# A change to a kernel

A Trainium2 kernel in raw Bass. Each change is traced through the code before it is run; then its result is given, and at the end why.

## The inputs

From the reference program:

~~~python
kernel_name = 'mk_conv_seq_d2_conv_nchw512_594d44'
~~~

The reference program's inputs, by name, type and shape:

~~~text
x: float32 [8, 512, 32, 32]
L0_conv_w_qkv: float32 [1536, 512]
L0_conv_w_proj: float32 [512, 512]
L0_conv_gamma: float32 [512]
L0_conv_beta: float32 [512]
L1_conv_norm_w: float32 [512]
L1_conv_norm_b: float32 [512]
L1_conv_qkv_w: float32 [1536, 512]
L1_conv_qkv_b: float32 [1536]
L1_conv_proj_w: float32 [512, 512]
L1_conv_proj_b: float32 [512]
~~~

## The kernel

This version passes the check below. Parts that the changes do not touch are left out, as marked.

~~~python
import math
from contextlib import ExitStack
import concourse.bass as bass
from concourse import mybir
F32 = mybir.dt.float32
F16 = mybir.dt.float16
ALU = mybir.AluOpType
ACT = mybir.ActivationFunctionType
AX = mybir.AxisListType
P = 128
HALF = 64
COLS = 512
EPS = 1e-5
WEIGHT_SCALE = 16.0
SHIFT_UNIT = 1024.0
HEADROOM = 256.0
class Tally:
    def __init__(self, sem, lead, first, per, tail, batches):
        self.sem, self.lead, self.first, self.per, self.tail = sem, lead, first, per, tail
        self.batches = batches
        self.start = [0]
        for n in range(len(per)):
            self.start.append(self.start[-1] + lead[n] + first[n] + (batches - 1) * per[n] + tail[n])
    def value(self, layer, when, n):
        base = self.start[layer]
        if isinstance(when, str) and when == "lead":
            return base + n
        base += self.lead[layer] + n
        if isinstance(when, str) and when == "tail":
            return base + self.first[layer] + (self.batches - 1) * self.per[layer]
        if isinstance(when, int) and when == 0:
            return base
        return base + self.first[layer] - self.per[layer] + when * self.per[layer]
SLOTS = 32
QK_SLOTS = range(1, 13)
TURN_SLOTS = {12: 0, 13: 1}
NORM_SLOT = 13
QUEUE_FIRST = 14
V_LAST = 26
PROJ_LAST = 30
MAX_FIRST = 15
SHIFT_A_CHAIN, SHIFT_B_CHAIN = 23, 31
PV_OFFSETS = {1: 0, 3: 1, 5: 2, 6: 3}
NEXT_X_PAIR, NEXT_X_SLOT = 2, 27
STATS_SLOT, VAR_SLOT, FACTOR_SLOT = 2, 14, 17
APPLY_SLOTS = {18: 0, 20: 1, 22: 2, 24: 3}
GPSIMD_SHARE = (0, 2)
def max_order():
    a = [(0, k) for k in range(16)]
    b = [(1, k) for k in range(16)]
    return a + b[:2] + [(0, None)] + b[2:] + [(1, None)]
def max_slots():
    found = {t: [] for t in range(SLOTS)}
    n = 0
    for t in range(MAX_FIRST, 24):
        found[t] += [n, n + 1]
        n += 2
    found[24] += [n]
    n += 1
    for t in range(24, 31):
        found[t] += [n, n + 1]
        n += 2
    found[31] += [n]
    return found
def spread(costs, first, last):
    total, done, n, out = sum(costs), 0.0, 0, {}
    for t in range(first, last + 1):
        k = n
        while n < len(costs) and done < total * (t + 1 - first) / (last + 1 - first) - 1e-9:
            done += costs[n]
            n += 1
        out[t] = (k, n)
    assert n == len(costs)
    return out
# ... lines 75 to 78 left out
):
    NB, C, N = x.shape
    CT = C // P
    PAIRS = C // P
    HEADS = 2 * PAIRS
    MT = N // P
    NH = N // COLS
    QT = COLS // P
    WCOLS = 4 * C
    BSLOTS = PAIRS * SLOTS
    UNITS = 2 * NH * PAIRS
    RING = 4
    GROUP = 64
    EXP_SCALE = float(HALF) ** -0.5 / WEIGHT_SCALE ** 2
    VW = 136
    VL = 72
    SHIFT_BONUS = math.log(HEADROOM) / EXP_SCALE / SHIFT_UNIT
    assert (CT, PAIRS, MT, NH, 2 * NH * MT) == (4, 4, 8, 2, SLOTS)
    MAX_ORDER, MAX_SLOTS = max_order(), max_slots()
    N_MAX = len(MAX_ORDER)
    def step_items(layer, first, p):
        items = [("qk", p, k) for k in range(4)]
        if p or not first:
            items += [("turn", (p - 1) % PAIRS, 0), ("turn", (p - 1) % PAIRS, 1)]
        if layer == 0 and not first and p in (1, 2):
            items += [("norm", p - 1, 0)]
        items += [("v", p, 0), ("v", p, 1)]
        if p == 0 and not first:
            items += [("proj", ot, nh) for ot in range(CT) for nh in range(NH)]
        return items
# ... lines 109 to 115 left out
        first = isinstance(when, int) and when == 0
        return [it for p in range(PAIRS) for it in step_items(layer, first, p)]
    KINDS = ("lead", 0, 1, "tail")
    ORDER = [{k: items_of(layer, k) for k in KINDS} for layer in range(2)]
    INDEX = [{k: {it: n for n, it in enumerate(ORDER[layer][k])} for k in KINDS} for layer in range(2)]
    HIGHS = [{k: {it: n for n, it in enumerate(i for i in ORDER[layer][k] if i[0] != "norm")} for k in KINDS}
             for layer in range(2)]
    assert all(len(ORDER[layer][k]) % 2 == 0 for layer in range(2) for k in KINDS)
    def kind(when):
        return when if isinstance(when, str) else (0 if isinstance(when, int) and when == 0 else 1)
    def index(layer, when, item):
        return INDEX[layer][kind(when)][item]
    def high_index(layer, when, item):
        return HIGHS[layer][kind(when)][item]
    def queue_slots(first, p):
        items = [("v", p, 0), ("v", p, 1)]
        last = V_LAST
        if p == 0 and not first:
            items += [("proj", ot, nh) for ot in range(CT) for nh in range(NH)]
            last = PROJ_LAST
        flat = [(it, k) for it in items for k in range(4 * 3 * CT if it[0] == "v" else 3 * CT)]
        found = {}
        for t, (k0, k1) in spread([1.0 if it[0] == "v" else 4.0 for it, _ in flat], QUEUE_FIRST, last).items():
            parts = {}
            for it, k in flat[k0:k1]:
                parts.setdefault(it, []).append(k)
            found[t] = [(it, ks[0], ks[-1] + 1) for it, ks in parts.items()]
        return found
    def evictions(first, p):
        found = {t: [] for t in range(SLOTS)}
        for k in range(4):
            found[QK_SLOTS[3 * k + 2] + 1].append(("qk", p, k))
        if p or not first:
            for t, half in TURN_SLOTS.items():
                found[t + 1].append(("turn", (p - 1) % PAIRS, half))
        for t, parts in queue_slots(first, p).items():
            for it, _, k1 in parts:
                if k1 == (4 * 3 * CT if it[0] == "v" else 3 * CT):
                    found[t + 1].append(it)
        return found
    with ExitStack() as ctx:
        def sb(name, shape, dt):
            return ctx.enter_context(nc.sbuf_tensor(name, shape, dt))
        def bank(name):
            return ctx.enter_context(nc.psum_tensor(name, [P, COLS], F32))
        def both(n):
            return list(n) if isinstance(n, (list, tuple)) else [n, n]
        def tally(name, lead, per, first=None, tail=0):
            return Tally(ctx.enter_context(nc.semaphore(name)), both(lead), both(per if first is None else first),
                         both(per), both(tail), NB)
        y_dram = nc.dram_tensor("y_scratch", (NB, C, N), F32, kind="Internal").ap()
# ... lines 167 to 190 left out
        maxes = sb("maxes", [P, 2, 2 * MT], F32)
        row_max = sb("row_max", [P, 2, MT], F32)
# ... lines 193 to 211 left out
        const_ready = ctx.enter_context(nc.semaphore("const_ready"))
        const_step = ctx.enter_context(nc.semaphore("const_step"))
        params_in = ctx.enter_context(nc.semaphore("params_in"))
        params_ready = ctx.enter_context(nc.semaphore("params_ready"))
        def lens(table, k):
            return [len(table[layer][k]) for layer in range(2)]
# ... lines 218 to 225 left out
        g_free = tally("g_free", lens(ORDER, "lead"), lens(ORDER, 1), lens(ORDER, 0), lens(ORDER, "tail"))
        g_high = tally("g_high", lens(HIGHS, "lead"), lens(HIGHS, 1), lens(HIGHS, 0), lens(HIGHS, "tail"))
        q_copied = tally("q_copied", 32, 32 * PAIRS)
        k_copied = tally("k_copied", 32, 32 * PAIRS)
        max_made = tally("max_made", N_MAX, PAIRS * N_MAX)
        max_read = tally("max_read", N_MAX, PAIRS * N_MAX)
        max_joined = tally("max_joined", 2, HEADS)
        shift_ready = tally("shift_ready", 2, HEADS)
        shift_placed = [tally("shift_placed0", 16, 16 * PAIRS), tally("shift_placed1", 0, 16 * PAIRS, tail=16)]
        s_made = tally("s_made", 0, BSLOTS)
        p_made = tally("p_made", 0, BSLOTS)
        SHARE_V = [k for k in range(MT // 2) if k not in GPSIMD_SHARE]
# ... lines 238 to 243 left out
        ADDS = [CT, CT * NH]
# ... lines 245 to 253 left out
        def own(h):
            return slice(h * HALF, (h + 1) * HALF)
        def other_row(h):
            return HALF if h == 0 else 0
        def at(t, layer, when, n):
            return t.value(layer, when, n)
        def bank_of(layer, when, item):
            return g_bank[index(layer, when, item) % 2]
        def rest_wait(eng, layer, when, j):
            u, k = j // (MT // 2), j % (MT // 2)
            if k in GPSIMD_SHARE:
                eng.wait_ge(rest_g.sem, at(rest_g, layer, when, u * len(GPSIMD_SHARE) + GPSIMD_SHARE.index(k) + 1))
            else:
                eng.wait_ge(rest_v.sem, at(rest_v, layer, when, u * len(SHARE_V) + SHARE_V.index(k) + 1))
        def rest_of_exp(eng, layer, when, j, tally_of):
            u, mt = (2 * j) // MT, (2 * j) % MT
            eng.wait_ge(p_made.sem, at(p_made, layer, when, 2 * j + 2))
            eng.tensor_tensor(p_lo[:, u % 2, mt:mt + 2, :], p_f32[:, j % RING, :, :], p_hi[:, u % 2, mt:mt + 2, :],
                              ALU.subtract).then_inc(tally_of.sem, 1)
        @block.sync
        def _(sp):
            def copy_q(layer, when, p, st):
                sp.wait_ge(g_high.sem, at(g_high, layer, when, high_index(layer, when, ("qk", p, 1)) + 1))
                for h in range(2):
                    sp.dma_start(qa[own(1 - h), st, h, :], qa[own(h), st, h, :]).then_inc(q_copied.sem, 16)
            def copy_k(layer, when, p, st):
                sp.wait_ge(g_high.sem, at(g_high, layer, when, high_index(layer, when, ("qk", p, 3)) + 1))
                for h in range(2):
                    sp.dma_start(kb[own(h), st, h, :], ka[own(h), st, h, :]).then_inc(k_copied.sem, 16)
            def place_shift(layer, when, n, st, h):
                sp.wait_ge(max_read.sem, at(max_read, layer, when, n))
                r = other_row(h)
                sp.dma_start(qb[r:r + 1, st, h, :].rearrange("o (a n) -> o a n", a=MT), shift_rows[:, h, :])\
                    .then_inc(shift_placed[h].sem, 16)
            def load_x(source, which):
                for kt in range(CT):
                    sp.dma_start(x_in[:, kt, :], source[which, kt * P:(kt + 1) * P, :].rearrange("b p n -> p (b n)"))\
                        .then_inc(x_loaded.sem, 16)
            def store_y(layer, when, target, which):
                for ot in range(CT):
                    sp.wait_ge(res_added.sem, at(res_added, layer, when, (ot + 1) * ADDS[layer] // CT))
                    sp.dma_start(target[which, ot * P:(ot + 1) * P, :].rearrange("b p n -> p (b n)"), yb[:, ot, :])\
                        .then_inc(y_stored.sem, 16)
            SHIFT_A_READ = MAX_ORDER.index((0, None)) + 1
            def batch(layer, b, here, before, following, source, target):
                first = kind(b) == 0
                sp.wait_ge(x_low.sem, at(x_low, layer, b, 0))
                load_x(source, following)
                for p in range(PAIRS):
                    st = (p + 1) % 2
                    place_shift(layer, b, p * N_MAX, p % 2, 1)
                    copy_q(layer, b, p, st)
                    copy_k(layer, b, p, st)
                    place_shift(layer, b, p * N_MAX + SHIFT_A_READ, st, 0)
                    if p == (2, 1)[layer] and not first:
                        store_y(layer, b, target, before)
                    if p == PAIRS - 1:
                        if layer or not first:
                            sp.wait_ge(res_added.sem, at(res_added, layer, b, 0 if first else ADDS[layer]))
                        for ot in range(CT):
                            sp.dma_start(x_res[:, ot, :],
                                         source[here, ot * P:(ot + 1) * P, :].rearrange("b p n -> p (b n)"))\
                                .then_inc(res_loaded.sem, 16)
            sp.dma_start(biases[:, 1, 0:3 * CT], qkv_b1).then_inc(params_in, 16)
            sp.dma_start(biases[:, 1, 3 * CT:4 * CT], proj_b1).then_inc(params_in, 16)
            for n, a in enumerate((gamma0, beta0, norm_w1, norm_b1)):
                sp.dma_start(affine[:, n, :], a).then_inc(params_in, 16)
            for layer in range(2):
# ... lines 322 to 325 left out
                    sp.wait_ge(y_stored.sem, at(y_stored, layer, "lead", 0))
                    sp.wait_ge(norm_ready.sem, at(norm_ready, layer, "lead", 0))
                    sp.wait_ge(x_low.sem, at(x_low, layer, "lead", 0))
                for kt in range(CT):
                    if kt >= 2:
                        sp.wait_ge(w_low.sem, at(w_low, layer, "lead", kt - 1))
# ... lines 332 to 334 left out
                        load_x(source, slice(0, 1))
                copy_q(layer, "lead", -1, 0)
                copy_k(layer, "lead", -1, 0)
                place_shift(layer, "lead", SHIFT_A_READ, 0, 0)
                batch(layer, 0, slice(0, 1), None, slice(1, 2), source, target)
                with sp.Fori(1, NB) as b:
                    batch(layer, b, bass.ds(b, 1), bass.ds(b - 1, 1), bass.ds((b + 1) % NB, 1), source, target)
                place_shift(layer, "tail", 0, 0, 1)
                store_y(layer, "tail", target, slice(NB - 1, NB))
            sp.wait_ge(y_stored.sem, y_stored.start[2])
            for t in (q_copied, k_copied, *shift_placed):
# ... lines 346 to 349 left out
            def step(ins):
                steps[0] += 1
                ins.then_inc(const_step, 1)
                pool.wait_ge(const_step, steps[0])
# ... lines 354 to 370 left out
            def power(layer, when, which):
                pool.wait_ge(var_ready.sem, at(var_ready, layer, when, which + 1))
                pool.tensor_tensor(rstd[:, :], var[:, :], minus_half[:, :], ALU.pow).then_inc(rstd_ready.sem, 1)
            def batch(layer, b):
                for j in range(BSLOTS // 2):
                    if layer == 0 and kind(b) and j in (1 * SLOTS // 2 + 8, 2 * SLOTS // 2 + 8):
                        power(layer, b, j // (SLOTS // 2) - 1)
                    if j % (MT // 2) in GPSIMD_SHARE:
                        rest_of_exp(pool, layer, b, j, rest_g)
# ... lines 380 to 387 left out
        def _(pe):
            def claim(layer, when, item):
                n = index(layer, when, item)
                if layer or kind(when) != "lead" or n >= 2:
                    pe.wait_ge(g_free.sem, at(g_free, layer, when, n - 1))
# ... lines 393 to 408 left out
            def proj_terms(ot, nh):
# ... lines 410 to 415 left out
                return terms
            def products(layer, when, item, k0=0, k1=None, p1=0):
                what, a, n = item
                g = bank_of(layer, when, item)
                if what == "v":
                    terms = [t for j in range(4) for t in v_terms(p1, 4 * n + j)]
                    areas = [g[:, j * P:(j + 1) * P] for j in range(4)]
                else:
                    terms = qk_terms(p1, n) if what == "qk" else proj_terms(a, n)
                    areas = [g[:, :]]
                run = len(terms) // len(areas)
                k1 = len(terms) if k1 is None else k1
                if k0 == 0:
                    claim(layer, when, item)
                for k in range(k0, k1):
                    last = pe.matmul(areas[k // run], *terms[k], start=(k % run == 0), stop=(k % run == run - 1))
                if k1 == len(terms):
                    last.then_inc(g_made.sem, 1)
            def max_use(layer, when, p, n, st):
                h, k = MAX_ORDER[n]
                if layer or kind(when) != "lead" or n >= 2:
                    pe.wait_ge(max_read.sem, at(max_read, layer, when, p * N_MAX + n - 1))
                m = m_bank[n % 2]
                if k is None:
                    pe.wait_ge(shift_ready.sem, at(shift_ready, layer, when, 2 * p + h + 1))
                    pe.transpose(m[0:MT, 0:HALF].bitcast(F16), shift[:, h, :], ident16[:, :]).then_inc(max_made.sem, 1)
                else:
                    nt, mh = k // 2, k % 2
                    pe.matmul(m[:, :], qa[:, st, h, nt * P:(nt + 1) * P], ka[:, st, h, mh * COLS:(mh + 1) * COLS],
                              start=True, stop=True).then_inc(max_made.sem, 1)
            def turn_output(layer, when, p, half):
                item = ("turn", p, half)
                claim(layer, when, item)
                pe.wait_ge(o_read.sem, at(o_read, layer, when, 0 if p == PAIRS - 1 else 4 * (p + 1)))
                g = bank_of(layer, when, item)
                for j in range(QT):
                    last = pe.transpose(g[:, j * P:(j + 1) * P], o_pair[:, half * QT + j, :], ident[:, :])
                last.then_inc(g_made.sem, 1)
            def average(layer, when, which):
                claim(layer, when, ("norm", which, 0))
                pe.wait_ge(stats_ready.sem, at(stats_ready, layer, when, which + 1))
                pe.matmul(bank_of(layer, when, ("norm", which, 0))[:, 0:2 * CT], group_mean[:, :], gs[:, :],
                          start=True, stop=True).then_inc(g_made.sem, 1)
            def scores(layer, b, T):
                p, h, nh, mt = T // SLOTS, (T % SLOTS) // (NH * MT), (T // MT) % NH, T % MT
                st = p % 2
                s = s_bank[T % 2]
                if layer or kind(b) != 0 or T >= 2:
                    pe.wait_ge(p_made.sem, at(p_made, layer, b, T - 1))
                if T % (NH * MT) == 0:
                    pe.wait_ge(shift_placed[h].sem, at(shift_placed[h], layer, b, 16 * (p + h)))
                if T % SLOTS == 0:
                    pe.wait_ge(k_copied.sem, at(k_copied, layer, b, 32 * p))
                keys, queries = slice(mt * P, (mt + 1) * P), slice(nh * COLS, (nh + 1) * COLS)
                pe.matmul(s[:, :], ka[:, st, h, keys], qa[:, st, h, queries], start=True, stop=False)
                pe.matmul(s[:, :], kb[:, st, h, keys], qb[:, st, h, queries], start=False, stop=True)\
                    .then_inc(s_made.sem, 1)
            def weighted_sum(layer, when, u, k):
                h, st, buf = (u // 2) % 2, (u // 4) % 2, u % 2
                o = o_bank[buf]
                if k == 0:
# ... lines 477 to 481 left out
                    if u % 4 == 0:
                        pe.wait_ge(g_free.sem, at(g_free, layer, when, index(layer, when, ("v", u // 4 - 1, 1)) + 1 if u else 0))
                for mt in range(MT):
                    hi = p_hi[:, buf, mt, k * P:(k + 1) * P]
# ... lines 486 to 491 left out
                if k == QT - 1:
                    last.then_inc(o_made.sem, 1)
            def batch(layer, b):
                first = kind(b) == 0
                for p in range(PAIRS):
                    st1, p1 = (p + 1) % 2, (p + 1) % PAIRS
                    queue = queue_slots(first, p)
                    for t in range(SLOTS):
                        T = p * SLOTS + t
                        scores(layer, b, T)
                        if t == MAX_FIRST:
                            pe.wait_ge(q_copied.sem, at(q_copied, layer, b, 32 * (p + 1)))
                            pe.wait_ge(g_free.sem, at(g_free, layer, b, index(layer, b, ("qk", p, 3)) + 1))
                        for n in MAX_SLOTS[t]:
                            max_use(layer, b, p, n, st1)
                        if t in QK_SLOTS:
                            if p == PAIRS - 1 and t == QK_SLOTS[0]:
                                pe.wait_ge(x_low.sem, at(x_low, layer, b, CT))
                            n = t - QK_SLOTS[0]
                            products(layer, b, ("qk", p, n // 3), 4 * (n % 3), 4 * (n % 3) + 4, p1)
                        if t in TURN_SLOTS and (p or not first):
                            turn_output(layer, b, (p - 1) % PAIRS, TURN_SLOTS[t])
                        if t == NORM_SLOT and layer == 0 and not first and p in (1, 2):
                            average(layer, b, p - 1)
                        for item, k0, k1 in queue.get(t, []):
                            products(layer, b, item, k0, k1, p1)
                        u = T // MT - 1
                        if T % MT in PV_OFFSETS and (u >= 0 or not first):
                            weighted_sum(layer, b, u, PV_OFFSETS[T % MT])
            pe.wait_ge(const_ready, 1)
            for layer in range(2):
                pe.wait_ge(w_low.sem, at(w_low, layer, "lead", CT))
                pe.wait_ge(x_low.sem, at(x_low, layer, "lead", CT))
                for item in ORDER[layer]["lead"]:
                    products(layer, "lead", item)
                pe.wait_ge(q_copied.sem, at(q_copied, layer, "lead", 32))
                for n in range(N_MAX):
                    max_use(layer, "lead", 0, n, 0)
                batch(layer, 0)
                with pe.Fori(1, NB) as b:
                    batch(layer, b)
                for k in range(QT):
                    weighted_sum(layer, "tail", -1, k)
                for half in range(2):
                    turn_output(layer, "tail", PAIRS - 1, half)
                pe.wait_ge(g_free.sem, at(g_free, layer, "tail", index(layer, "tail", ("turn", PAIRS - 1, 1)) + 1))
                for ot in range(CT):
                    for nh in range(NH):
# ... lines 540 to 544 left out
        def _(act):
            def high(layer, when, item, p1, st):
                what, a, n = item
                act.wait_ge(g_made.sem, at(g_made, layer, when, index(layer, when, item) + 1))
                g = bank_of(layer, when, item)
                cols = slice((n % 2) * COLS, (n % 2 + 1) * COLS)
                if what == "qk":
                    c = (n // 2) * CT + p1
                    for h in range(2):
                        last = act.activation((qa, ka)[n // 2][own(h), st, h, cols], g[own(h), :], ACT.Identity,
                                              bias=biases[own(h), layer, c:c + 1])
                elif what == "v":
                    last = act.activation(v[:, st, 4 * n:4 * n + 4, :, 0:HALF],
                                          g[:, :].rearrange("p (m h d) -> p m h d", m=4, h=2), ACT.Copy)
                elif what == "turn":
                    last = act.activation(o_hi[:, a, cols], g[:, :], ACT.Identity,
                                          bias=biases[:, layer, 2 * CT + a:2 * CT + a + 1])
                else:
                    last = act.activation(yb[:, a, cols], g[:, :], ACT.Identity,
                                          bias=biases[:, layer, 3 * CT + a:3 * CT + a + 1],
                                          scale=1.0 / WEIGHT_SCALE ** 2)
                last.then_inc(g_high.sem, 1)
            def x_split(layer, when, kt):
                if layer == 0:
                    act.wait_ge(x_loaded.sem, at(x_loaded, layer, when, 16 * CT))
                else:
                    act.wait_ge(x_normed.sem, at(x_normed, layer, when, kt + 1))
                act.activation(x_hi[:, kt, :], x_in[:, kt, :], ACT.Copy).then_inc(x_high.sem, 1)
            def apply_norm(layer, when, ot):
                if ot == 0:
                    act.wait_ge(norm_ready.sem, at(norm_ready, layer, when, 1))
                act.activation(yb[:, ot, :], yb[:, ot, :], ACT.Identity, bias=norm_b[:, ot:ot + 1],
                               scale=norm_a[:, ot:ot + 1]).then_inc(y_scaled.sem, 1)
            def exps(layer, b, T):
                u, j = T // MT, T // 2
                act.wait_ge(s_made.sem, at(s_made, layer, b, T + 1))
                if T % MT == 0 and (layer or kind(b) != 0 or u >= 2):
                    act.wait_ge(o_made.sem, at(o_made, layer, b, u - 1))
                if T % 2 == 0 and not (kind(b) == 0 and layer == 0 and j < RING):
                    rest_wait(act, layer, b, j - RING)
                s = s_bank[T % 2]
                act.activation(p_f32[:, j % RING, T % 2, :], s[:, :], ACT.Exp, scale=EXP_SCALE)
                act.activation(p_hi[:, u % 2, T % MT, :], s[:, :], ACT.Exp, scale=EXP_SCALE).then_inc(p_made.sem, 1)
            def batch(layer, b):
                first = kind(b) == 0
                for p in range(PAIRS):
                    evict = evictions(first, p)
                    for t in range(SLOTS):
                        T = p * SLOTS + t
                        for item in evict[t]:
                            if item == ("proj", 0, 0):
                                act.wait_ge(y_stored.sem, at(y_stored, layer, b, 0))
                            high(layer, b, item, (p + 1) % PAIRS, (p + 1) % 2)
                        if p == NEXT_X_PAIR and NEXT_X_SLOT <= t < NEXT_X_SLOT + CT:
                            if t == NEXT_X_SLOT:
                                act.wait_ge(g_made.sem, at(g_made, layer, b, index(layer, b, ("v", p, 1)) + 1))
                            x_split(layer, b, t - NEXT_X_SLOT)
                        if layer == 0 and p == 1 and not first and t in APPLY_SLOTS:
                            apply_norm(layer, b, APPLY_SLOTS[t])
                        exps(layer, b, T)
# ... lines 605 to 608 left out
                    act.wait_ge(g_made.sem, at(g_made, layer, "lead", 0))
                for kt in range(CT):
                    act.wait_ge(w_loaded[kt].sem, at(w_loaded[kt], layer, "lead", 32))
# ... lines 612 to 619 left out
                act.wait_ge(y_stored.sem, at(y_stored, layer, "tail", 0))
# ... lines 621 to 626 left out
        def _(dve):
            def low(layer, when, item, p1, st):
                what, a, n = item
                dve.wait_ge(g_high.sem, at(g_high, layer, when, high_index(layer, when, item) + 1))
                g = bank_of(layer, when, item)
                cols = slice((n % 2) * COLS, (n % 2 + 1) * COLS)
                if what == "qk":
                    c = (n // 2) * CT + p1
                    upper, lower = ((qa, qb), (ka, ka))[n // 2]
                    for h in range(2):
                        rows = own(h) if n < 2 else own(1 - h)
                        last = dve.scalar_tensor_tensor(out=lower[rows, st, h, cols], in0=g[own(h), :],
                                                        scalar=biases[own(h), layer, c:c + 1],
                                                        in1=upper[own(h), st, h, cols], op0=ALU.add, op1=ALU.subtract)
                elif what == "v":
                    last = dve.tensor_tensor(v[:, st, 4 * n:4 * n + 4, :, VL:VL + HALF],
                                             g[:, :].rearrange("p (m h d) -> p m h d", m=4, h=2),
                                             v[:, st, 4 * n:4 * n + 4, :, 0:HALF], ALU.subtract)
                elif what == "turn":
                    last = dve.scalar_tensor_tensor(out=o_lo[:, a, cols], in0=g[:, :],
                                                    scalar=biases[:, layer, 2 * CT + a:2 * CT + a + 1],
                                                    in1=o_hi[:, a, cols], op0=ALU.add, op1=ALU.subtract)
                elif layer == 0:
                    last = dve.bn_stats(bn[:, a, n, :], yb[:, a, cols])
                else:
                    if a == 0 and n == 0:
                        dve.wait_ge(res_loaded.sem, at(res_loaded, layer, when, 0))
                    dve.tensor_tensor(yb[:, a, cols], yb[:, a, cols], x_res[:, a, cols], ALU.add)\
                        .then_inc(res_added.sem, 1)
                    last = dve.engine_nop()
                last.then_inc(g_free.sem, 1)
            def max_read_out(layer, when, p, n):
                h, k = MAX_ORDER[n]
                dve.wait_ge(max_made.sem, at(max_made, layer, when, p * N_MAX + n + 1))
                m = m_bank[n % 2]
                if k is None:
                    dve.tensor_copy(shift_rows[:, h, :], m[0:MT, 0:HALF].bitcast(F16)).then_inc(max_read.sem, 1)
                else:
                    dve.tensor_reduce(maxes[:, h, k:k + 1], m[:, :], AX.X, ALU.max).then_inc(max_read.sem, 1)
            def make_shift(layer, when, p, n, h):
                dve.wait_ge(max_read.sem, at(max_read, layer, when, p * N_MAX + n))
                halves = maxes[:, h, :].rearrange("p (a b) -> p a b", b=2)
                dve.tensor_tensor(row_max[:, h, :], halves[:, :, 0], halves[:, :, 1], ALU.max).then_inc(max_joined.sem, 1)
                dve.wait_ge(max_joined.sem, at(max_joined, layer, when, 2 * p + h + 1))
                dve.tensor_scalar(shift[:, h, :], row_max[:, h, :], -1.0 / SHIFT_UNIT, SHIFT_BONUS, ALU.mult, ALU.add)\
                    .then_inc(shift_ready.sem, 1)
            def divide(layer, when, u):
                h, nh = (u // 2) % 2, u % 2
                dve.wait_ge(o_made.sem, at(o_made, layer, when, u + 1))
                if u % 4 == 0 and u:
                    dve.wait_ge(g_made.sem, at(g_made, layer, when, index(layer, when, ("turn", u // 4 - 1, 1)) + 1))
                if u == 0 and kind(when) != 0:
                    dve.wait_ge(g_made.sem, at(g_made, layer, when, index(layer, when, ("turn", PAIRS - 1, 1)) + 1))
                o = o_bank[u % 2][:, 0:QT * (HALF + 1)].rearrange("p (q d) -> p q d", d=HALF + 1)
                dve.reciprocal(recip[:, u % 2, :], o[:, :, HALF]).then_inc(o_recip.sem, 1)
                dve.wait_ge(o_recip.sem, at(o_recip, layer, when, u + 1))
                dve.tensor_tensor(o_pair[:, nh * QT:(nh + 1) * QT, own(h)], o[:, :, 0:HALF],
                                  recip[:, u % 2, :].unsqueeze(2).to_broadcast([P, QT, HALF]), ALU.mult)\
                    .then_inc(o_read.sem, 1)
            def x_normalise(layer, when, kt, which):
                dve.wait_ge(x_loaded.sem, at(x_loaded, layer, when, 16 * CT))
                dve.tensor_scalar(x_in[:, kt, :], x_in[:, kt, :], next_a[:, which, kt:kt + 1].rearrange("p b o -> p (b o)"),
                                  next_b[:, which, kt:kt + 1].rearrange("p b o -> p (b o)"), ALU.mult, ALU.add)\
                    .then_inc(x_normed.sem, 1)
            def x_rest(layer, when, kt):
                dve.wait_ge(x_high.sem, at(x_high, layer, when, kt + 1))
                dve.tensor_tensor(x_lo[:, kt, :], x_in[:, kt, :], x_hi[:, kt, :], ALU.subtract).then_inc(x_low.sem, 1)
            class Norm:
                def __init__(self, layer, when):
                    self.layer, self.when, self.n = layer, when, 0
                def link(self, ins):
                    self.n += 1
                    ins.then_inc(links.sem, 1)
                    dve.wait_ge(links.sem, at(links, self.layer, self.when, self.n))
                def moments(self, which):
                    layer, when = self.layer, self.when
                    if which == 0:
                        dve.wait_ge(g_free.sem, at(g_free, layer, when, index(layer, when, ("proj", CT - 1, NH - 1)) + 1))
                    dve.memset(tmp[:, :], 0.0)
                    for ot in range(CT):
                        last = dve.bn_aggr(mv[:, ot, :], bn[:, ot, :, :].rearrange("p a s -> p (a s)"))
                    self.link(last)
                    dve.tensor_copy(gs[:, 0:CT], mv[:, :, 0])
                    self.link(dve.tensor_tensor(tmp[:, :], mv[:, :, 0], mv[:, :, 0], ALU.mult))
                    dve.tensor_tensor(gs[:, CT:2 * CT], tmp[:, :], mv[:, :, 1], ALU.add).then_inc(stats_ready.sem, 1)
# ... lines 712 to 721 left out
                def factors(self, which, place):
                    a_out, b_out = (norm_a[:, :], norm_b[:, :]) if which == 0 else \
                        (next_a[:, place, :].rearrange("p b o -> p (b o)"), next_b[:, place, :].rearrange("p b o -> p (b o)"))
                    dve.wait_ge(rstd_ready.sem, at(rstd_ready, self.layer, self.when, which + 1))
                    self.link(dve.tensor_tensor(a_out, rstd[:, :], affine[:, 2 * which, :], ALU.mult))
                    self.link(dve.tensor_tensor(tmp[:, :], gm[:, 0:CT], a_out, ALU.mult))
                    dve.tensor_tensor(b_out, affine[:, 2 * which + 1, :], tmp[:, :], ALU.subtract).then_inc(norm_ready.sem, 1)
# ... lines 729 to 739 left out
            def batch(layer, b, before, following):
                first = kind(b) == 0
                norm = Norm(layer, b)
                for p in range(PAIRS):
                    evict = evictions(first, p)
                    for t in range(SLOTS):
                        T = p * SLOTS + t
                        if t == 0:
                            max_read_out(layer, b, p - 1, N_MAX - 1)
                        if t == SHIFT_A_CHAIN:
                            make_shift(layer, b, p, 16, 0)
                        if t == SHIFT_B_CHAIN:
                            make_shift(layer, b, p, N_MAX - 1, 1)
                        for n in MAX_SLOTS[t]:
                            if n < N_MAX - 1:
                                max_read_out(layer, b, p, n)
                        j = T // 2 - 1
                        if T % 2 == 0 and (j >= 0 or not first) and j % (MT // 2) in SHARE_V:
                            rest_of_exp(dve, layer, b, j, rest_v)
                        if T % MT == 0 and (T >= 2 * MT or not first):
                            divide(layer, b, T // MT - 2)
                        for item in evict[t]:
                            low(layer, b, item, (p + 1) % PAIRS, (p + 1) % 2)
                        T_x = T - NEXT_X_PAIR * SLOTS - NEXT_X_SLOT
                        if layer == 1 and -1 <= T_x < CT - 1:
                            x_normalise(layer, b, T_x + 1, following)
                        if 1 <= T_x < CT + 1:
                            x_rest(layer, b, T_x - 1)
                        if layer == 0 and not first and p in (1, 2):
                            if t == STATS_SLOT:
                                norm.moments(p - 1)
                            if t == VAR_SLOT:
                                norm.variance(p - 1)
                            if t == FACTOR_SLOT:
                                norm.factors(p - 1, before)
                            if p == 1 and t - 1 in APPLY_SLOTS:
                                norm.add(APPLY_SLOTS[t - 1])
                assert norm.n == (0 if first else links.per[layer]), norm.n
# ... lines 778 to 783 left out
            for layer in range(2):
                for kt in range(CT):
                    dve.wait_ge(w_high.sem, at(w_high, layer, "lead", kt + 1))
# ... lines 787 to 792 left out
                    x_rest(layer, "lead", kt)
                for item in ORDER[layer]["lead"]:
                    low(layer, "lead", item, 0, 0)
                for n in range(N_MAX - 1):
                    if n == 16:
                        make_shift(layer, "lead", 0, 16, 0)
                    max_read_out(layer, "lead", 0, n)
                make_shift(layer, "lead", 0, N_MAX - 1, 1)
                batch(layer, 0, None, slice(1, 2))
                with dve.Fori(1, NB) as b:
                    batch(layer, b, bass.ds(b - 1, 1), bass.ds((b + 1) % NB, 1))
                max_read_out(layer, "tail", -1, N_MAX - 1)
                if (MT // 2 - 1) in SHARE_V:
                    rest_of_exp(dve, layer, "tail", -1, rest_v)
                divide(layer, "tail", -2)
# ... lines 808 to 820 left out
_INS = ["x", "L0_conv_w_qkv", "L0_conv_w_proj", "L0_conv_gamma", "L0_conv_beta", "L1_conv_norm_w", "L1_conv_norm_b",
        "L1_conv_qkv_w", "L1_conv_qkv_b", "L1_conv_proj_w", "L1_conv_proj_b"]
_TURNED = {"L0_conv_w_qkv", "L0_conv_w_proj", "L1_conv_qkv_w", "L1_conv_proj_w"}
def kernel(**inputs):
# ... lines 825 to 830 left out
    for name in _INS:
# ... lines 832 to 841 left out
        args.append(nc.dram_tensor(f"in_{name}_dram", a.shape, _mybir.dt.from_np(a.dtype), kind="ExternalInput").ap())
    args.append(nc.dram_tensor("out_0_dram", (b, c, h * w), _mybir.dt.float32, kind="ExternalOutput").ap())
# ... lines 844 to 847 left out
~~~

## The check

Each version is built for the chip and then run in the instruction-level simulator with its race detector on. The run must end, and the outputs must be finite and agree with the reference within bounds. A version can fail by a data race, a semaphore race, a deadlock, NaN or inf, wrong values, a read of memory that it has not written, or a refusal by the build. The simulator fills memory that was never written with NaN and refuses most reads of bytes that still belong to an earlier tile. The race detector takes semaphore waits and drains, with what follows from them, as order. Queue order serves between TensorE's matmuls and transposes, except in the row-tile case below; on another engine it does not order a compute instruction's write after an earlier compute instruction's read, whatever the distance. It also counts as data races, when nothing orders them, two engines on one PSUM bank and 32-partition quadrant, reads included; two matmuls from different row tiles of one tiling mode into one bank and quadrant; and two Pool instructions in which different Q7 cores both read or both write the same 16 partitions, the cores being counted from each operand's start partition. A wait on an engine's compute instruction covers its earlier compute instructions. Most reads of SBUF or PSUM bytes last written under another tensor's name are refused, padding included.

## Change 1, to the kernel above

~~~diff
--- before.py
+++ after.py
@@ -33,34 +33,30 @@
         return base + self.first[layer] - self.per[layer] + when * self.per[layer]
 SLOTS = 32
 QK_SLOTS = range(1, 13)
-TURN_SLOTS = {12: 0, 13: 1}
-NORM_SLOT = 13
-QUEUE_FIRST = 14
-V_LAST = 26
+TURN_SLOTS = {12: 0, 15: 1}
+NORM_SLOT = 14
+QUEUE_FIRST = (14, 16, 16, 14)
+V_LAST = (29, 29, 23, 29)
 PROJ_LAST = 30
-MAX_FIRST = 15
-SHIFT_A_CHAIN, SHIFT_B_CHAIN = 23, 31
+MAX_B_SLOTS, SHIFT_B_CHAIN = 11, 11
+MAX_A_FIRST, SHIFT_A_CHAIN = 13, 28
 PV_OFFSETS = {1: 0, 3: 1, 5: 2, 6: 3}
-NEXT_X_PAIR, NEXT_X_SLOT = 2, 27
-STATS_SLOT, VAR_SLOT, FACTOR_SLOT = 2, 14, 17
-APPLY_SLOTS = {18: 0, 20: 1, 22: 2, 24: 3}
+NEXT_X_PAIR, NEXT_X_SLOTS = 2, {25: 0, 27: 1, 29: 2, 31: 3}
+NORMALISE_SLOTS = {8: 0, 10: 1, 12: 2, 14: 3}
+STATS_SLOT, VAR_SLOT, FACTOR_SLOT = 2, 15, 18
+APPLY_SLOTS = {19: 0, 21: 1, 23: 2, 25: 3}
 GPSIMD_SHARE = (0, 2)
 def max_order():
-    a = [(0, k) for k in range(16)]
-    b = [(1, k) for k in range(16)]
-    return a + b[:2] + [(0, None)] + b[2:] + [(1, None)]
+    tiles = [[(h, k) for k in range(16)] for h in range(2)]
+    return tiles[1] + [(1, None)] + tiles[0] + [(0, None)]
 def max_slots():
     found = {t: [] for t in range(SLOTS)}
-    n = 0
-    for t in range(MAX_FIRST, 24):
-        found[t] += [n, n + 1]
-        n += 2
-    found[24] += [n]
-    n += 1
-    for t in range(24, 31):
-        found[t] += [n, n + 1]
-        n += 2
-    found[31] += [n]
+    for n in range(16):
+        found[n * MAX_B_SLOTS // 16].append(n)
+    found[SHIFT_B_CHAIN + 1].append(16)
+    for n in range(16):
+        found[MAX_A_FIRST + n * (SHIFT_A_CHAIN - MAX_A_FIRST) // 16].append(17 + n)
+    found[SHIFT_A_CHAIN + 1].append(33)
     return found
 def spread(costs, first, last):
     total, done, n, out = sum(costs), 0.0, 0, {}
@@ -96,12 +92,15 @@
     assert (CT, PAIRS, MT, NH, 2 * NH * MT) == (4, 4, 8, 2, SLOTS)
     MAX_ORDER, MAX_SLOTS = max_order(), max_slots()
     N_MAX = len(MAX_ORDER)
+    N_B = N_MAX // 2
     def step_items(layer, first, p):
         items = [("qk", p, k) for k in range(4)]
         if p or not first:
-            items += [("turn", (p - 1) % PAIRS, 0), ("turn", (p - 1) % PAIRS, 1)]
+            items += [("turn", (p - 1) % PAIRS, 0)]
         if layer == 0 and not first and p in (1, 2):
             items += [("norm", p - 1, 0)]
+        if p or not first:
+            items += [("turn", (p - 1) % PAIRS, 1)]
         items += [("v", p, 0), ("v", p, 1)]
         if p == 0 and not first:
             items += [("proj", ot, nh) for ot in range(CT) for nh in range(NH)]
@@ -129,13 +128,13 @@
         return HIGHS[layer][kind(when)][item]
     def queue_slots(first, p):
         items = [("v", p, 0), ("v", p, 1)]
-        last = V_LAST
+        last = V_LAST[p]
         if p == 0 and not first:
             items += [("proj", ot, nh) for ot in range(CT) for nh in range(NH)]
             last = PROJ_LAST
         flat = [(it, k) for it in items for k in range(4 * 3 * CT if it[0] == "v" else 3 * CT)]
         found = {}
-        for t, (k0, k1) in spread([1.0 if it[0] == "v" else 4.0 for it, _ in flat], QUEUE_FIRST, last).items():
+        for t, (k0, k1) in spread([1.0 if it[0] == "v" else 4.0 for it, _ in flat], QUEUE_FIRST[p], last).items():
             parts = {}
             for it, k in flat[k0:k1]:
                 parts.setdefault(it, []).append(k)
@@ -227,11 +226,11 @@
         g_high = tally("g_high", lens(HIGHS, "lead"), lens(HIGHS, 1), lens(HIGHS, 0), lens(HIGHS, "tail"))
         q_copied = tally("q_copied", 32, 32 * PAIRS)
         k_copied = tally("k_copied", 32, 32 * PAIRS)
-        max_made = tally("max_made", N_MAX, PAIRS * N_MAX)
-        max_read = tally("max_read", N_MAX, PAIRS * N_MAX)
-        max_joined = tally("max_joined", 2, HEADS)
-        shift_ready = tally("shift_ready", 2, HEADS)
-        shift_placed = [tally("shift_placed0", 16, 16 * PAIRS), tally("shift_placed1", 0, 16 * PAIRS, tail=16)]
+        max_made = tally("max_made", N_MAX - N_B, PAIRS * N_MAX)
+        max_read = tally("max_read", N_MAX - N_B, PAIRS * N_MAX)
+        max_joined = tally("max_joined", 1, HEADS)
+        shift_ready = tally("shift_ready", 1, HEADS)
+        shift_placed = [tally("shift_placed0", 16, 16 * PAIRS), tally("shift_placed1", 0, 16 * PAIRS)]
         s_made = tally("s_made", 0, BSLOTS)
         p_made = tally("p_made", 0, BSLOTS)
         SHARE_V = [k for k in range(MT // 2) if k not in GPSIMD_SHARE]
@@ -259,6 +258,8 @@
             return t.value(layer, when, n)
         def bank_of(layer, when, item):
             return g_bank[index(layer, when, item) % 2]
+        def shifts_until(n0, h):
+            return 1 if n0 < 0 else 2 * (n0 // N_MAX) + 2 - h
         def rest_wait(eng, layer, when, j):
             u, k = j // (MT // 2), j % (MT // 2)
             if k in GPSIMD_SHARE:
@@ -294,17 +295,15 @@
                     sp.wait_ge(res_added.sem, at(res_added, layer, when, (ot + 1) * ADDS[layer] // CT))
                     sp.dma_start(target[which, ot * P:(ot + 1) * P, :].rearrange("b p n -> p (b n)"), yb[:, ot, :])\
                         .then_inc(y_stored.sem, 16)
-            SHIFT_A_READ = MAX_ORDER.index((0, None)) + 1
             def batch(layer, b, here, before, following, source, target):
                 first = kind(b) == 0
                 sp.wait_ge(x_low.sem, at(x_low, layer, b, 0))
                 load_x(source, following)
                 for p in range(PAIRS):
                     st = (p + 1) % 2
-                    place_shift(layer, b, p * N_MAX, p % 2, 1)
                     copy_q(layer, b, p, st)
+                    place_shift(layer, b, p * N_MAX + N_B, p % 2, 1)
                     copy_k(layer, b, p, st)
-                    place_shift(layer, b, p * N_MAX + SHIFT_A_READ, st, 0)
                     if p == (2, 1)[layer] and not first:
                         store_y(layer, b, target, before)
                     if p == PAIRS - 1:
@@ -314,6 +313,7 @@
                             sp.dma_start(x_res[:, ot, :],
                                          source[here, ot * P:(ot + 1) * P, :].rearrange("b p n -> p (b n)"))\
                                 .then_inc(res_loaded.sem, 16)
+                    place_shift(layer, b, (p + 1) * N_MAX, st, 0)
             sp.dma_start(biases[:, 1, 0:3 * CT], qkv_b1).then_inc(params_in, 16)
             sp.dma_start(biases[:, 1, 3 * CT:4 * CT], proj_b1).then_inc(params_in, 16)
             for n, a in enumerate((gamma0, beta0, norm_w1, norm_b1)):
@@ -335,11 +335,10 @@
                         load_x(source, slice(0, 1))
                 copy_q(layer, "lead", -1, 0)
                 copy_k(layer, "lead", -1, 0)
-                place_shift(layer, "lead", SHIFT_A_READ, 0, 0)
+                place_shift(layer, "lead", N_MAX - N_B, 0, 0)
                 batch(layer, 0, slice(0, 1), None, slice(1, 2), source, target)
                 with sp.Fori(1, NB) as b:
                     batch(layer, b, bass.ds(b, 1), bass.ds(b - 1, 1), bass.ds((b + 1) % NB, 1), source, target)
-                place_shift(layer, "tail", 0, 0, 1)
                 store_y(layer, "tail", target, slice(NB - 1, NB))
             sp.wait_ge(y_stored.sem, y_stored.start[2])
             for t in (q_copied, k_copied, *shift_placed):
@@ -431,16 +430,16 @@
                     last = pe.matmul(areas[k // run], *terms[k], start=(k % run == 0), stop=(k % run == run - 1))
                 if k1 == len(terms):
                     last.then_inc(g_made.sem, 1)
-            def max_use(layer, when, p, n, st):
+            def max_use(layer, when, n0, n, st):
                 h, k = MAX_ORDER[n]
-                if layer or kind(when) != "lead" or n >= 2:
-                    pe.wait_ge(max_read.sem, at(max_read, layer, when, p * N_MAX + n - 1))
+                if layer or kind(when) != "lead" or n >= N_B + 2:
+                    pe.wait_ge(max_read.sem, at(max_read, layer, when, n0 + n - 1))
                 m = m_bank[n % 2]
                 if k is None:
-                    pe.wait_ge(shift_ready.sem, at(shift_ready, layer, when, 2 * p + h + 1))
+                    pe.wait_ge(shift_ready.sem, at(shift_ready, layer, when, shifts_until(n0, h)))
                     pe.transpose(m[0:MT, 0:HALF].bitcast(F16), shift[:, h, :], ident16[:, :]).then_inc(max_made.sem, 1)
                 else:
-                    nt, mh = k // 2, k % 2
+                    nt, mh = k % MT, k // MT
                     pe.matmul(m[:, :], qa[:, st, h, nt * P:(nt + 1) * P], ka[:, st, h, mh * COLS:(mh + 1) * COLS],
                               start=True, stop=True).then_inc(max_made.sem, 1)
             def turn_output(layer, when, p, half):
@@ -499,11 +498,13 @@
                     for t in range(SLOTS):
                         T = p * SLOTS + t
                         scores(layer, b, T)
-                        if t == MAX_FIRST:
-                            pe.wait_ge(q_copied.sem, at(q_copied, layer, b, 32 * (p + 1)))
-                            pe.wait_ge(g_free.sem, at(g_free, layer, b, index(layer, b, ("qk", p, 3)) + 1))
                         for n in MAX_SLOTS[t]:
-                            max_use(layer, b, p, n, st1)
+                            if n == N_B:
+                                pe.wait_ge(q_copied.sem, at(q_copied, layer, b, 32 * (p + 1)))
+                            if n in (N_B, N_B + MT):
+                                item = ("qk", p, 2 + (n - N_B) // MT)
+                                pe.wait_ge(g_free.sem, at(g_free, layer, b, index(layer, b, item) + 1))
+                            max_use(layer, b, p * N_MAX, n, p % 2 if n < N_B else st1)
                         if t in QK_SLOTS:
                             if p == PAIRS - 1 and t == QK_SLOTS[0]:
                                 pe.wait_ge(x_low.sem, at(x_low, layer, b, CT))
@@ -525,8 +526,9 @@
                 for item in ORDER[layer]["lead"]:
                     products(layer, "lead", item)
                 pe.wait_ge(q_copied.sem, at(q_copied, layer, "lead", 32))
-                for n in range(N_MAX):
-                    max_use(layer, "lead", 0, n, 0)
+                pe.wait_ge(g_free.sem, at(g_free, layer, "lead", index(layer, "lead", ("qk", -1, 3)) + 1))
+                for n in range(N_B, N_MAX):
+                    max_use(layer, "lead", -N_B, n, 0)
                 batch(layer, 0)
                 with pe.Fori(1, NB) as b:
                     batch(layer, b)
@@ -595,10 +597,10 @@
                             if item == ("proj", 0, 0):
                                 act.wait_ge(y_stored.sem, at(y_stored, layer, b, 0))
                             high(layer, b, item, (p + 1) % PAIRS, (p + 1) % 2)
-                        if p == NEXT_X_PAIR and NEXT_X_SLOT <= t < NEXT_X_SLOT + CT:
-                            if t == NEXT_X_SLOT:
+                        if p == NEXT_X_PAIR and t in NEXT_X_SLOTS:
+                            if NEXT_X_SLOTS[t] == 0:
                                 act.wait_ge(g_made.sem, at(g_made, layer, b, index(layer, b, ("v", p, 1)) + 1))
-                            x_split(layer, b, t - NEXT_X_SLOT)
+                            x_split(layer, b, NEXT_X_SLOTS[t])
                         if layer == 0 and p == 1 and not first and t in APPLY_SLOTS:
                             apply_norm(layer, b, APPLY_SLOTS[t])
                         exps(layer, b, T)
@@ -655,19 +657,20 @@
                         .then_inc(res_added.sem, 1)
                     last = dve.engine_nop()
                 last.then_inc(g_free.sem, 1)
-            def max_read_out(layer, when, p, n):
+            def max_read_out(layer, when, n0, n):
                 h, k = MAX_ORDER[n]
-                dve.wait_ge(max_made.sem, at(max_made, layer, when, p * N_MAX + n + 1))
+                dve.wait_ge(max_made.sem, at(max_made, layer, when, n0 + n + 1))
                 m = m_bank[n % 2]
                 if k is None:
                     dve.tensor_copy(shift_rows[:, h, :], m[0:MT, 0:HALF].bitcast(F16)).then_inc(max_read.sem, 1)
                 else:
                     dve.tensor_reduce(maxes[:, h, k:k + 1], m[:, :], AX.X, ALU.max).then_inc(max_read.sem, 1)
-            def make_shift(layer, when, p, n, h):
-                dve.wait_ge(max_read.sem, at(max_read, layer, when, p * N_MAX + n))
-                halves = maxes[:, h, :].rearrange("p (a b) -> p a b", b=2)
-                dve.tensor_tensor(row_max[:, h, :], halves[:, :, 0], halves[:, :, 1], ALU.max).then_inc(max_joined.sem, 1)
-                dve.wait_ge(max_joined.sem, at(max_joined, layer, when, 2 * p + h + 1))
+            def make_shift(layer, when, n0, h):
+                n = N_B - 1 if h else N_MAX - 1
+                dve.wait_ge(max_read.sem, at(max_read, layer, when, n0 + n))
+                dve.tensor_tensor(row_max[:, h, :], maxes[:, h, 0:MT], maxes[:, h, MT:2 * MT], ALU.max)\
+                    .then_inc(max_joined.sem, 1)
+                dve.wait_ge(max_joined.sem, at(max_joined, layer, when, shifts_until(n0, h)))
                 dve.tensor_scalar(shift[:, h, :], row_max[:, h, :], -1.0 / SHIFT_UNIT, SHIFT_BONUS, ALU.mult, ALU.add)\
                     .then_inc(shift_ready.sem, 1)
             def divide(layer, when, u):
@@ -744,15 +747,12 @@
                     evict = evictions(first, p)
                     for t in range(SLOTS):
                         T = p * SLOTS + t
-                        if t == 0:
-                            max_read_out(layer, b, p - 1, N_MAX - 1)
                         if t == SHIFT_A_CHAIN:
-                            make_shift(layer, b, p, 16, 0)
+                            make_shift(layer, b, p * N_MAX, 0)
                         if t == SHIFT_B_CHAIN:
-                            make_shift(layer, b, p, N_MAX - 1, 1)
+                            make_shift(layer, b, p * N_MAX, 1)
                         for n in MAX_SLOTS[t]:
-                            if n < N_MAX - 1:
-                                max_read_out(layer, b, p, n)
+                            max_read_out(layer, b, p * N_MAX, n)
                         j = T // 2 - 1
                         if T % 2 == 0 and (j >= 0 or not first) and j % (MT // 2) in SHARE_V:
                             rest_of_exp(dve, layer, b, j, rest_v)
@@ -760,11 +760,10 @@
                             divide(layer, b, T // MT - 2)
                         for item in evict[t]:
                             low(layer, b, item, (p + 1) % PAIRS, (p + 1) % 2)
-                        T_x = T - NEXT_X_PAIR * SLOTS - NEXT_X_SLOT
-                        if layer == 1 and -1 <= T_x < CT - 1:
-                            x_normalise(layer, b, T_x + 1, following)
-                        if 1 <= T_x < CT + 1:
-                            x_rest(layer, b, T_x - 1)
+                        if layer == 1 and p == NEXT_X_PAIR and t in NORMALISE_SLOTS:
+                            x_normalise(layer, b, NORMALISE_SLOTS[t], following)
+                        if T - 1 - NEXT_X_PAIR * SLOTS in NEXT_X_SLOTS:
+                            x_rest(layer, b, NEXT_X_SLOTS[T - 1 - NEXT_X_PAIR * SLOTS])
                         if layer == 0 and not first and p in (1, 2):
                             if t == STATS_SLOT:
                                 norm.moments(p - 1)
@@ -793,15 +792,13 @@
                     x_rest(layer, "lead", kt)
                 for item in ORDER[layer]["lead"]:
                     low(layer, "lead", item, 0, 0)
-                for n in range(N_MAX - 1):
-                    if n == 16:
-                        make_shift(layer, "lead", 0, 16, 0)
-                    max_read_out(layer, "lead", 0, n)
-                make_shift(layer, "lead", 0, N_MAX - 1, 1)
+                for n in range(N_B, N_MAX):
+                    if n == N_MAX - 1:
+                        make_shift(layer, "lead", -N_B, 0)
+                    max_read_out(layer, "lead", -N_B, n)
                 batch(layer, 0, None, slice(1, 2))
                 with dve.Fori(1, NB) as b:
                     batch(layer, b, bass.ds(b - 1, 1), bass.ds((b + 1) % NB, 1))
-                max_read_out(layer, "tail", -1, N_MAX - 1)
                 if (MT // 2 - 1) in SHARE_V:
                     rest_of_exp(dve, layer, "tail", -1, rest_v)
                 divide(layer, "tail", -2)
~~~

### Trace

1. The hunks, in order.
   - Constants: turn half 1 goes from slot 13 to 15, the norm slot to 14. `QUEUE_FIRST` and `V_LAST` become per-pair tuples. Next-x, normalise, variance, factor and apply slots move.
   - `max_order`/`max_slots`: head 1 tiles first (n 0..15, shift n=16), then head 0 (17..32, shift 33), in new slots.
   - `step_items`: norm sits between the two turns, which changes g_bank parities and g_free/g_made indices.
   - `queue_slots`: per-pair bounds.
   - Tallies: max_made and max_read lead 17, max_joined and shift_ready lead 1, shift_placed1 tail removed. `shifts_until` is added.
   - sync: `place_shift` calls move and the tail call goes.
   - PE: `max_use` takes n0; its q_copied/g_free waits move to n=17 and n=25; k is split as nt=k%8, mh=k//8. The lead gets a g_free wait.
   - ACT: x_split slots.
   - DVE: max_read_out, make_shift, x_normalise and x_rest placements; the tail read is removed.

2. max_slots by hand. Head 1: n=0,1 in slot 0, n=2 in slot 1, ..., n=15 in slot 10 (165//16); n=16 in slot 12. Head 0 is slot 13 + i*15//16: i=0,1 give 13 (n=17,18), i=2 gives 14 (n=19), i=3 gives 15 (n=20), i=4 gives 16 (n=21), i=15 gives 27 (n=32). n=33 is in slot 29. All 34 numbers appear once, and N_B is 17.

3. Do the counters match? In the lead, n=17..33 with n0=-17 produces counts 1..17, matching lead 17. In batch 0, n=0 waits for value 17-1=16, the read of n=32, which is the previous user of bank 0. n=1 waits for the read of n=33 in bank 1. At layer 1's lead, n=17 (bank 1) waits only for start-1, which leaves out the read of n=33 in bank 1. However, the new lead line `pe.wait_ge(g_free.sem, at(g_free, layer, "lead", index(layer, "lead", ("qk", -1, 3)) + 1))` waits on a later DVE instruction, which covers that read.

4. Shift counts: `2 * (n0 // N_MAX) + 2 - h` gives 2p+1 for head 1 and 2p+2 for head 0, after a lead of 1. DVE makes them in the same order (slot 11, then slot 28). The join `maxes[:, h, 0:MT]` with `maxes[:, h, MT:2 * MT]` agrees with nt=k%8, mh=k//8. Before it DVE waits for all 16 reads, so no stale scalar or tile is read.

5. Inputs of the maxima. Columns 0..511 of ka come from qk 2, the rest from qk 3. Tiles 17..24 wait for qk 2 and tile 25 on for qk 3, with q_copied at 17. Head 1 of pair p uses `p % 2`, data whose waits PE already passed in the preceding pair or in the lead. Rewriting that buffer belongs to pair p+1, after a g_made later than these PE reads.

6. shift_placed: head 1's row is placed after n=16 is read and needed at t=16, value 16(p+1); head 0's is placed at the end of pair p and needed at t=0 of the next, value 16+16(p+1). Both counts agree, and dropping the tail is consistent. shift_rows is rewritten only after PE has passed the corresponding placement wait.

7. Next x: for p=2 the V items run in slots 16..23, 12 products per slot; ACT waits at slot 25 for g_made of ("v", 2, 1). x_rest runs at T=90, 92, 94, 96; PE waits for x_low at pair 3 t=1. Of pair 3's maxima, DVE at T=96 needs only n=0,1, made by PE at t=0. That closes.

8. Now the g queue. Can a claim by PE in slot t depend on a DVE action in slot t+1? DVE in slot t+1 first runs `for n in MAX_SLOTS[t]: max_read_out(...)` for its own slot, before `low`, so it would need PE's slot t+1 maxima. This must be checked for each pair.

9. Pair 0, not first (each Fori iteration). Costs: 96 V products of 1.0 and 8×12 proj terms of 4.0, total 96+384=480. Slots 14..30 are 17. Slot 14 takes products until done ≥ 28.24, so 0..28. Slot 15 runs until ≥ 56.47, so 29..56. Hence slot 15 holds v0 29..47 and v1 0..8.

10. Item order there: qk 0..3 are indices 0..3, turn(3,0) is 4, turn(3,1) is 5, v0 is 6, v1 is 7. In slot 14 v0 claims with value 6-1=5, so turn(3,0) must be freed; DVE does that in slot 13, which needs PE only to slot 13. In slot 15 PE runs scores, `max_use(20)`, turn(3,1), the remainder of v0, then v1 from k0=0.

11. The v1 claim: `pe.wait_ge(g_free.sem, at(g_free, layer, when, n - 1))` with n=7 needs six frees in this batch, so turn(3,1) (index 5) must be freed. `evictions` puts it at `found[t + 1]`, slot 15+1=16. The `low` of that turn therefore runs in DVE slot 16.

12. What does DVE do before that `low`? In slot 16, `MAX_SLOTS[16]` is [21]. `max_read_out` waits for max_made at p*34+21+1=22 in this batch. PE has issued n=0..20 by slot 15, giving 21 at most. n=21 is issued in PE slot 16, after the slot 15 queue items. DVE executes its stream in order, so `low` of turn(3,1) cannot be reached.

13. Is there another way out? g_free gets its increments from DVE's `low`, with norm's elsewhere, and pair 0 has no norm item. ACT's `high` of the turn in slot 16 can run, but it raises only g_high. So PE waits for g_free, which waits for DVE, which waits for max_made from PE: a closed cycle independent of timing. In the former version turn half 1 was evicted in slot 14, before the first max slot 15, so the v1 claim in slot 15 could be met.

14. Is this path reached? `batch(layer, 0, ..., slice(1, 2))` loads a second image, so NB is at least 2 and the Fori runs. Batch 0 comes first: pair 0 has no turn and V is spread at 6 per slot; pairs 1 to 3 start v1 at slots 22, 20 and 22, long after slot 16. For pairs 1 and 2 in the loop, v0 at slot 16 needs norm freed; that free is in the omitted variance, called in DVE slot 15. Pair 3 starts v0 at 14, but turn half 1 lies in the other bank and v0 ends at slot 21, so g_made order holds.

15. Parts of add, variance, weighted_sum, proj_terms, qk_terms, v_terms and items_of are not shown; the cycle uses none of them. No new operand form is illegal, and no race was found in the lead or batch 0. The first fault met is the cycle at layer 0, first loop iteration, pair 0, slot 15, certain on every schedule. The forecast is a hang.

Verdict before the run: it deadlocks (chance of passing: 4 in 100).

### Result

The version deadlocked.

~~~text
DeadlockException: Deadlock detected!
simulate(): machine quiescent with 25 timeline(s) still parked — deadlock:
  core 0 I-15692: parked on SemWait { wait: SyncWait { sync_type: semaphore, id: 125, ant_name: Some("s_made"), wait_mode: sem_ge_reg, wait_value: None, wait_reg: Some("Activation_tmp_15688") }, receive_overhead_ns: 4 }
  core 0 I-182: parked on SemWait { wait: SyncWait { sync_type: semaphore, id: 120, ant_name: Some("max_read"), wait_mode: sem_ge_reg, wait_value: None, wait_reg: Some("SP_tmp_179") }, receive_overhead_ns: 0 }
  core 0 I-18973: parked on SemWait { wait: SyncWait { sync_type: semaphore, id: 119, ant_name: Some("max_made"), wait_mode: sem_ge_reg, wait_value: None, wait_reg: Some("DVE_tmp_18970") }, receive_overhead_ns: 7 }
  core 0 I-4536: parked on SemWait { wait: SyncWait { sync_type: semaphore, id: 115, ant_name: Some("g_free"), wait_mode: sem_ge_reg, wait_value: None, wait_reg: Some("PE_tmp_4046") }, receive_overhead_ns: 29 }
[cut]
~~~

## Trying a fix

Steps 9 to 13 found it: PE parked on g_free is the v1 claim, DVE on max_made is the read of n=21, while Activation (s_made) and SP (max_read) starve behind them. Repair: v1 must claim after slot 15; delaying pair 0's queue preserves turn and norm order.

~~~diff
--- before.py
+++ after.py
@@ -36,5 +36,5 @@
 TURN_SLOTS = {12: 0, 15: 1}
 NORM_SLOT = 14
-QUEUE_FIRST = (14, 16, 16, 14)
+QUEUE_FIRST = (16, 16, 16, 14)
 V_LAST = (29, 29, 23, 29)
 PROJ_LAST = 30
~~~

Cost 480 over slots 16..30 is 32 per slot, so v1 first claims in slot 17, after DVE's slot 16 can free the turn using only n=21. V ends in slot 18; projections start in 19, eight terms per slot, each claim a slot or more after its bank is freed. In batch 0 v1 starts near slot 23. Risk: a fault in later pairs or layer 1 that the deadlock hid, particularly around left-out waits. Chance of passing: 80 in 100.

The patched version passed the check.

The run passed, so the cycle is gone on the simulated schedule; the patched version was not run on a chip. The patch cures the fault at its source and gives up pair 0's V products in slots 14 and 15, packing its loop queue more densely. "using only n=21" holds for the maxima alone: in slot 16 `divide` also waits for o_made and for the turn's g_made. Moving the turn earlier, with the norm, could also serve, but was not run.

## Why change 1 failed

The rule comes from the code: when in-order streams wait on one another, no wait may depend on work that its own engine issues later. The old slots kept it by evicting turn half 1 in slot 14, before the pair's own max reads began in slot 15. A chip would hang too: the Trainium skill's page on debugging hangs names unsatisfiable semaphore waits as a cause, and VectorE's queue is strict FIFO (not run).

The trace in hindsight. The forecast of a hang was right. Steps 9 to 13 decided it; the 0..28 and 29..56 split, six frees for index 7, and 22 needed against 21 issued all recount correctly.

Step 14 is false in one number: "pairs 1 to 3 start v1 at slots 22, 20 and 22". Pair 1 spreads 96 products over slots 16 to 29; seven slots reach exactly 48 at slot 22, so v1 starts at 23. The conclusion there stands.

Step 6 goes too far with "only after PE has passed the corresponding placement wait": no printed `scores` wait stands between layer 0's last head 0 placement and the copy into `shift_rows` in layer 1's lead. The patched version's run reported no race there.

Step 14 also relies on the left-out variance for the norm's free. The message does not print the layer or pair; its `sem_ge_reg` waits fit the loop, and the pass of the patched version, which changes only pair 0's first queue slot, bears out the pair.

To carry over. When slots of a software-pipelined schedule move, check for each wait, bank claims included, that neither the instruction it waits for nor any earlier wait in that instruction's queue depends, directly or through another engine, on work that the waiting engine issues after the wait. Do so for every kind of batch, including the one with the densest queue.
